# A change to a kernel

A Trainium2 kernel in raw Bass. Each change is traced through the code before it is run; then its result is given, and at the end why.

## The inputs

From the reference program:

~~~python
kernel_name = 'mk_xattn_seq_d1_seqx_r2_e184a8'
~~~

The reference program's inputs, by name, type and shape:

~~~text
x: float32 [2, 2048, 640]
ctx_2048: float32 [2, 154, 1024]
L0_xattn_Wq: float32 [640, 640]
L0_xattn_Wk: float32 [640, 1024]
L0_xattn_Wv: float32 [640, 1024]
L0_xattn_Wk_ip: float32 [640, 1024]
L0_xattn_Wv_ip: float32 [640, 1024]
L0_xattn_Wo: float32 [640, 640]
L0_xattn_bo: float32 [640]
~~~

## The kernel

This version passes the check below.

~~~python
from contextlib import ExitStack
import numpy as np
import concourse.bass as bass
from concourse import mybir
ACT = mybir.ActivationFunctionType
ALU = mybir.AluOpType
AXIS = mybir.AxisListType
F32 = mybir.dt.float32
F32R = mybir.dt.float32r
P = 128
BATCHES, SEQ, C, CTX_C = 2, 2048, 640, 1024
HEADS, KEYS, BRANCHES = 20, 77, 2
D = C // HEADS
SCALE = float(np.float32(1.0) / np.sqrt(np.float32(D)))
GROUP = P // D
GROUPS = C // P
CTX_CHUNKS = CTX_C // P
N = 256
SUB = N // P
TILES = BATCHES * SEQ // N
STEPS = TILES // BATCHES
UNITS = TILES * GROUPS
BLK = BRANCHES * KEYS
BLOCKS = P // D
MAIN = BLOCKS * D
REST = BLK - MAIN
KEY_BLOCKS = BLOCKS + 1
ROWS = GROUP * SUB * BLK
VALUES = 2 * BATCHES
PASSES = 3
STEPS_OF_PRODUCT = PASSES * GROUPS
OUT_LAG = 9
VALUE_LAG = 4
Q_AHEAD = 2
PAIR = 2
WARM_UP = 5
PIECES = [(0, 1), (1, 2), (2, 4), (4, 6), (6, 8)]
DMA = 16
class Unit:
    def __init__(self, t, c):
        carry, c = divmod(c, GROUPS * BATCHES)
        self.t, self.c = t + carry, c
        self.batch, self.g = divmod(c, GROUPS)
        self.slot = c % 2
        self.fixed = isinstance(self.t, int)
    def plus(self, k):
        return Unit(self.t, self.c + k)
    def tile_plus(self, k):
        return Unit(self.t, self.c - self.g + k * GROUPS)
    def number(self, scale=1, plus=0):
        return self.t * (GROUPS * BATCHES * scale) + (self.c * scale + plus)
    def tile(self, scale=1, plus=0):
        return self.t * (BATCHES * scale) + (self.batch * scale + plus)
    def uses_of_slot(self, scale=1):
        return self.t * (GROUPS * BATCHES // 2 * scale) + (self.c // 2 + 1) * scale
    def exists(self):
        return not self.fixed or 0 <= self.t < STEPS
def wait(eng, sem, value):
    if not isinstance(value, int) or value > 0:
        eng.wait_ge(sem, value)
def build(nc, x_d, ctx_d, wq_d, wk_d, wv_d, wo_d, bo_d, out_d):
    with ExitStack() as stack:
        def sbuf(name, shape, dt=F32, scope=stack):
            return scope.enter_context(nc.sbuf_tensor(name, shape, dt))
        def psum(name):
            return stack.enter_context(nc.psum_tensor(name, [P, 512], F32))
        def sem(name):
            return stack.enter_context(nc.semaphore(name))
        wq_hi = sbuf("wq_hi", [P, GROUPS, C], F32R)
        wo_hi = sbuf("wo_hi", [P, GROUPS, C], F32R)
        with ExitStack() as raw:
            wq_raw = sbuf("wq_raw", [P, GROUPS, C], scope=raw)
            wo_raw = sbuf("wo_raw", [P, GROUPS, C], scope=raw)
        wq_lo = sbuf("wq_lo", [P, GROUPS, C], F32R)
        wo_lo = sbuf("wo_lo", [P, GROUPS, C], F32R)
        keys = sbuf("keys", [P, GROUPS, BATCHES, BRANCHES, KEYS])
        v = sbuf("v", [P, GROUPS, VALUES, P])
        v_chan = sbuf("v_chan", [P, GROUPS, BATCHES, BRANCHES * P])
        bo = sbuf("bo", [P, GROUPS])
        ident = sbuf("ident", [P, P])
        x_raw = sbuf("x_raw", [P, GROUPS, N])
        x_hi = sbuf("x_hi", [P, BATCHES, GROUPS, N], F32R)
        x_lo = sbuf("x_lo", [P, BATCHES, GROUPS, N], F32R)
        q = sbuf("q", [P, 2, N])
        row_neg = sbuf("row_neg", [P, GROUP, SUB * BRANCHES])
        row_sum = sbuf("row_sum", [P, GROUP, SUB * BRANCHES])
        row_inv = sbuf("row_inv", [P, 2, GROUP * SUB, BRANCHES])
        probs = sbuf("probs", [P, 2, ROWS + BRANCHES * D])
        turned = sbuf("turned", [P, 2, KEY_BLOCKS, GROUP * SUB, D])
        p_main = sbuf("p_main", [P, 2, BLOCKS, GROUP, SUB, D])
        p_last = sbuf("p_last", [P, 2, BLOCKS, GROUP, SUB, D])
        bounce_d = nc.dram_tensor("bounce_d", (GROUPS, P, KEY_BLOCKS, GROUP * SUB * D), F32, kind="Internal").ap()
        with ExitStack() as before:
            stage = [sbuf(f"stage{i}", [P, CTX_CHUNKS * C], scope=before) for i in range(BRANCHES)]
            ctx = sbuf("ctx", [P, BRANCHES, CTX_CHUNKS, BATCHES, KEYS], scope=before)
        attn_hi = sbuf("attn_hi", [P, BATCHES, GROUPS, N], F32R)
        attn_lo = sbuf("attn_lo", [P, BATCHES, GROUPS, N], F32R)
        res = sbuf("res", [P, GROUPS, N])
        y = sbuf("y", [P, 2, N])
        q_ps = psum("q_ps")
        x_ps = psum("x_ps")
        s_ps = stack.enter_context(nc.psum_tensor("s_ps", [P, GROUP, 512], F32))
        b_ps = [s_ps[:, 0, :], s_ps[:, 1, :]]
        a_ps = [s_ps[:, 2, :], s_ps[:, 3, :]]
        pv_ps = psum("pv_ps")
        v_ps = psum("v_ps")
        x_loaded = sem("x_loaded")
        wq_loaded, wo_loaded = sem("wq_loaded"), sem("wo_loaded")
        bo_loaded = sem("bo_loaded")
        ctx_loaded = [[sem(f"ctx_loaded{br}_{n}") for n in range(len(PIECES))] for br in range(BRANCHES)]
        wk_loaded = [[sem(f"wk_loaded{br}_{n}") for n in range(len(PIECES))] for br in range(BRANCHES)]
        wv_loaded = [[sem(f"wv_loaded{br}_{n}") for n in range(len(PIECES))] for br in range(BRANCHES)]
        wq_hi_done, wq_lo_done = sem("wq_hi_done"), sem("wq_lo_done")
        wo_hi_done, wo_lo_done = sem("wo_hi_done"), sem("wo_lo_done")
        consts = sem("consts")
        k_acc = sem("k_acc")
        k_done = sem("k_done")
        v_acc = sem("v_acc")
        v_kept = [sem(f"v_kept{n}") for n in range(2)]
        v_turned = sem("v_turned")
        v_done = sem("v_done")
        padded = sem("padded")
        x_hi_done, x_lo_done = sem("x_hi_done"), sem("x_lo_done")
        q_acc = sem("q_acc")
        q_done = sem("q_done")
        s_ready = sem("s_ready")
        max_done = sem("max_done")
        direct_done = sem("direct_done")
        sub_done, exp_done = sem("sub_done"), sem("exp_done")
        sum_done, inv_done = sem("sum_done"), sem("inv_done")
        p_done = sem("p_done")
        p_turned = sem("p_turned")
        bounced = [sem(f"bounced{n}") for n in range(2)]
        p_loaded = [sem(f"p_loaded{n}") for n in range(2)]
        pv_ready = [sem(f"pv_ready{n}") for n in range(2)]
        out_ready = sem("out_ready")
        y_done = sem("y_done")
        y_added = sem("y_added")
        last_added = sem("last_added")
        attn_hi_done, attn_lo_done = sem("attn_hi_done"), sem("attn_lo_done")
        res_loaded = [sem(f"res_loaded{m}") for m in range(GROUPS)]
        stored = sem("stored")
        K_ITEMS = BRANCHES * GROUPS
        k_banks = [a_ps, b_ps]
        v_banks = [pv_ps, v_ps]
        turn_banks = [x_ps, pv_ps, v_ps]
        def rows_of(j):
            return slice(j * D, (j + 1) * D)
        def group_cols(g):
            return slice(g // 2 * BATCHES * KEYS, (g // 2 + 1) * BATCHES * KEYS)
        def probs_of(u):
            return probs[:, u.slot, 0:ROWS].rearrange("p (j s n) -> p j s n", j=GROUP, s=SUB)
        def heads_of(half):
            return slice(half * PAIR, (half + 1) * PAIR)
        LAST = Unit(STEPS - 1, GROUPS)
        last_out = [x_ps, s_ps[:, 0, :], s_ps[:, 1, :], s_ps[:, 2, :], s_ps[:, 3, :], q_ps]
        LAST_CHUNKS = [LAST.plus(m) for m in range(-1, GROUPS)]
        def last_place(c):
            return x_raw[:, c.g, :] if c.number() >= LAST.number() else res[:, c.g, :]
        block = stack.enter_context(nc.Block())
        def stages(emit, first=0):
            def pair(t, first=0):
                for c in range(first, GROUPS * BATCHES):
                    emit(Unit(t, c))
            pair(0, first)
            with emit.engine.Fori(1, STEPS - 1) as t:
                pair(t)
            pair(STEPS - 1)
        @block.sync
        def _(sp):
            def pieces(weights, br, loaded, parts=range(len(PIECES)), with_ctx=False):
                w = stage[br][:].rearrange("p (k c) -> p k c", k=CTX_CHUNKS)
                for n in parts:
                    first, end = PIECES[n]
                    if with_ctx:
                        sp.dma_start(ctx[:, br, first:end], ctx_d[:, br, first:end]).then_inc(ctx_loaded[br][n], DMA)
                    sp.dma_start(w[:, first:end], weights[br, :, first:end]).then_inc(loaded[br][n], DMA)
            pieces(wk_d, 0, wk_loaded, with_ctx=True)
            pieces(wk_d, 1, wk_loaded, with_ctx=True)
            sp.wait_ge(k_acc, 1)
            pieces(wv_d, 0, wv_loaded, range(3))
            sp.dma_start(wq_raw[:], wq_d).then_inc(wq_loaded, DMA)
            pieces(wv_d, 0, wv_loaded, range(3, 4))
            sp.dma_start(x_raw[:], x_d[0, 0]).then_inc(x_loaded, DMA)
            pieces(wv_d, 0, wv_loaded, range(4, len(PIECES)))
            sp.dma_start(bo[:], bo_d).then_inc(bo_loaded, DMA)
            sp.wait_ge(k_acc, 2)
            pieces(wv_d, 1, wv_loaded)
            sp.wait_ge(x_lo_done, 1)
            sp.dma_start(x_raw[:], x_d[0, 1]).then_inc(x_loaded, DMA)
            sp.dma_start(wo_raw[:], wo_d).then_inc(wo_loaded, DMA)
            def store(c):
                wait(sp, y_added, c.number(1, 1))
                sp.dma_start(out_d.rearrange("s b p g n -> (s b) p g n")[c.tile(), :, c.g, :],
                             res[:, c.g, :]).then_inc(stored, DMA)
            def load_residual(c):
                wait(sp, stored, c.number(DMA, (1 - GROUPS) * DMA))
                if c.fixed and c.number() == 0:
                    sp.wait_ge(v_acc, BRANCHES)
                sp.dma_start(res[:, c.g, :], x_d[c.t, c.batch, :, c.g, :]).then_inc(res_loaded[c.g], DMA)
            def bounce(u):
                wait(sp, p_turned, u.number(2, 2))
                sp.dma_start(bounce_d[u.g].rearrange("p b n -> p (b n)"),
                             turned[:, u.slot].rearrange("p b q k -> p (b q k)")).then_inc(bounced[u.slot], DMA)
            def load_turned(u):
                uses = u.uses_of_slot(DMA)
                if u.fixed and u.number() == 0:
                    sp.wait_ge(padded, 3)
                wait(sp, pv_ready[u.slot], uses)
                wait(sp, bounced[u.slot], uses)
                for b in range(BLOCKS):
                    sp.dma_start(p_main[rows_of(b), u.slot].rearrange("k a j s n -> k a (j s n)"),
                                 bounce_d[u.g, :, b].rearrange("(a k) n -> k a n", a=BLOCKS)
                                 ).then_inc(p_loaded[u.slot], DMA)
                sp.dma_start(p_last[0:REST, u.slot].rearrange("k a j s n -> k a (j s n)"),
                             bounce_d[u.g, :, BLOCKS].rearrange("(a k) n -> k a n", a=BLOCKS)[0:REST]
                             ).then_inc(p_loaded[u.slot], DMA)
            def emit(u):
                ahead, old, new = u.tile_plus(2), u.plus(-OUT_LAG - 1), u.plus(GROUPS - OUT_LAG - 2)
                if u.plus(-1).exists():
                    bounce(u.plus(-1))
                if u.plus(-2).exists():
                    load_turned(u.plus(-2))
                if new.exists() and not (new.fixed and new.number() >= LAST.number()):
                    load_residual(new)
                if old.exists():
                    store(old)
                if u.g == 2 and ahead.exists():
                    wait(sp, x_lo_done, u.tile(1, 2))
                    sp.dma_start(x_raw[:], x_d[ahead.t, ahead.batch]).then_inc(x_loaded, DMA)
            emit.engine = sp
            stages(emit)
            final = LAST.plus(GROUPS - 1)
            load_residual(LAST.plus(-1))
            bounce(final)
            for u in (final.plus(-1), final):
                load_turned(u)
            for m in range(-5, -1):
                store(LAST.plus(m))
            for n, c in enumerate(LAST_CHUNKS):
                sp.wait_ge(last_added, n + 1)
                sp.dma_start(out_d[c.t, c.batch, :, c.g, :], last_place(c)).then_inc(stored, DMA)
            sp.wait_ge(stored, TILES * GROUPS * DMA)
        @block.gpsimd
        def _(pool):
            nc.gpsimd.memset(ident[:], 0.0).then_inc(consts, 1)
            pool.wait_ge(consts, 1)
            nc.gpsimd.affine_select(out=ident[:], in_=ident[:], compare_op=ALU.not_equal, fill=1.0, base=0,
                                    pattern=[[-1, P]], channel_multiplier=1).then_inc(consts, 1)
            nc.gpsimd.memset(v_chan[:, :, :, BLK:], 0.0).then_inc(padded, 1)
            nc.gpsimd.memset(probs[:, :, ROWS:], 0.0).then_inc(padded, 1)
            nc.gpsimd.memset(p_last[:], 0.0).then_inc(padded, 1)
            def split_x(u):
                wait(pool, x_hi_done, u.tile(1, 1))
                nc.gpsimd.tensor_tensor(x_lo[:, u.batch], x_raw[:], x_hi[:, u.batch].bitcast(F32),
                                        ALU.subtract).then_inc(x_lo_done, 1)
            def normalise(u):
                wait(pool, inv_done, u.number(1, 1))
                rows = probs_of(u).rearrange("p j s n -> p (j s) n")
                for br, keys in enumerate((slice(0, KEYS), slice(KEYS, BLK))):
                    size = keys.stop - keys.start
                    nc.gpsimd.tensor_tensor(rows[:, :, keys], rows[:, :, keys], row_inv[:, u.slot, :, br].unsqueeze(2)
                                            .broadcast_to([P, GROUP * SUB, size]), ALU.mult).then_inc(p_done, 1)
            def add_residual(c):
                wait(pool, y_done, c.number(1, 1))
                wait(pool, res_loaded[c.g], c.tile(DMA, DMA))
                nc.gpsimd.tensor_tensor(res[:, c.g, :], y[:, c.slot, :], res[:, c.g, :], ALU.add).then_inc(y_added, 1)
            def emit(u):
                ahead, last, chunk = u.tile_plus(1), u.plus(-1), u.plus(-OUT_LAG - 1)
                if last.exists():
                    normalise(last)
                if chunk.exists():
                    add_residual(chunk)
                if u.g == 1 and ahead.exists() and not (u.fixed and u.number() == 1):
                    split_x(ahead)
            split_x(Unit(0, 0))
            split_x(Unit(0, GROUPS))
            emit.engine = pool
            stages(emit)
            normalise(LAST.plus(GROUPS - 1))
            for m in range(-5, -1):
                add_residual(LAST.plus(m))
        @block.scalar
        def _(act):
            def keep_q(u):
                wait(act, q_acc, u.number(1, 1))
                nc.scalar.activation(q[:, u.slot, :], q_ps[:, 0:N], ACT.Copy).then_inc(q_done, 1)
            def exp_direct(u, heads):
                if heads[0] == 0:
                    wait(act, max_done, u.number(2, 1))
                for j in heads:
                    rows = probs_of(u)[:, j].rearrange("p s n -> p (s n)")
                    for i in range(SUB * BRANCHES):
                        cols = slice(i * KEYS, (i + 1) * KEYS)
                        done = nc.scalar.activation(rows[:, cols], s_ps[:, j, cols], ACT.Exp,
                                                    bias=row_neg[:, j, i:i + 1], accum_out=row_sum[:, j, i:i + 1])
                if heads[-1] == PAIR - 1:
                    done.then_inc(direct_done, 1)
            def exp(u):
                wait(act, sub_done, u.number(1, 1))
                rows = probs_of(u)[:, heads_of(1)]
                nc.scalar.activation(rows, rows, ACT.Exp).then_inc(exp_done, 1)
            def exps(u):
                exp_direct(u, range(0, 1))
                exp(u)
                exp_direct(u, range(1, PAIR))
            def split_x(u):
                wait(act, x_loaded, u.tile(DMA, DMA))
                wait(act, q_acc, u.number(1, -GROUPS))
                nc.scalar.activation(x_hi[:, u.batch], x_raw[:], ACT.Copy).then_inc(x_hi_done, 1)
            def add_bias(c):
                wait(act, out_ready, c.number(1, 1))
                wait(act, y_added, c.number(1, -1))
                nc.scalar.activation(y[:, c.slot, :], x_ps[:, 0:N], ACT.Identity, bias=bo[:, c.g:c.g + 1]).then_inc(y_done, 1)
            def attn_high(u):
                wait(act, pv_ready[u.slot], u.plus(2).uses_of_slot(DMA))
                nc.scalar.activation(attn_hi[:, u.batch, u.g, :], pv_ps[:, 0:N], ACT.Copy).then_inc(attn_hi_done, 1)
            def emit(u):
                ahead, nxt = u.tile_plus(2), u.plus(Q_AHEAD)
                chunk = u.plus(-OUT_LAG)
                exps(u)
                if u.plus(-VALUE_LAG).exists():
                    attn_high(u.plus(-VALUE_LAG))
                if nxt.exists():
                    keep_q(nxt)
                if chunk.exists():
                    add_bias(chunk)
                if u.g == GROUPS - 1 and ahead.exists():
                    split_x(ahead)
            def weight_high(hi, raw, loaded, done):
                act.wait_ge(loaded, DMA)
                nc.scalar.activation(hi, raw, ACT.Copy).then_inc(done, 1)
            def keep_keys(item):
                br, g = divmod(item, GROUPS)
                act.wait_ge(k_acc, br + 1)
                nc.scalar.activation(keys[:, g, :, br, :],
                                     k_banks[br][g % 2][:, group_cols(g)].rearrange("p (b n) -> p b n", b=BATCHES),
                                     ACT.Copy, scale=SCALE).then_inc(k_done, 1)
            def keep_v(br):
                act.wait_ge(v_acc, br + 1)
                nc.scalar.activation(v_chan[:, 0::2, :, br * KEYS:(br + 1) * KEYS],
                                     v_banks[0][:, 0:3 * BATCHES * KEYS].rearrange("p (g b n) -> p g b n", g=3, b=BATCHES),
                                     ACT.Copy).then_inc(v_kept[0], 1)
            def place_v(g):
                act.wait_ge(v_turned, g + 1)
                nc.scalar.activation(v[:, g], turn_banks[g % 3][:].rearrange("p (i c) -> p i c", i=VALUES),
                                     ACT.Copy).then_inc(v_done, 1)
            act.wait_ge(consts, 2)
            for item in range(K_ITEMS):
                keep_keys(item)
            weight_high(wq_hi[:], wq_raw[:], wq_loaded, wq_hi_done)
            split_x(Unit(0, 0))
            keep_v(0)
            keep_q(Unit(0, 0))
            exps(Unit(0, 0))
            keep_q(Unit(0, 1))
            split_x(Unit(0, GROUPS))
            for k in range(3):
                weight_high(wo_hi[:, k], wo_raw[:, k], wo_loaded, wo_hi_done)
            keep_v(1)
            exps(Unit(0, 1))
            keep_q(Unit(0, 2))
            for g in range(GROUPS):
                place_v(g)
            keep_q(Unit(0, 3))
            for k in range(3, GROUPS):
                weight_high(wo_hi[:, k], wo_raw[:, k], wo_loaded, wo_hi_done)
            act.wait_ge(bo_loaded, DMA)
            emit.engine = act
            stages(emit, 2)
            final = LAST.plus(GROUPS - 1)
            add_bias(LAST.plus(-4))
            attn_high(final.plus(-3))
            add_bias(LAST.plus(-3))
            attn_high(final.plus(-2))
            add_bias(LAST.plus(-2))
            attn_high(final.plus(-1))
            attn_high(final)
        @block.vector
        def _(dve):
            dve.wait_ge(consts, 2)
            def weight_low(hi, raw, lo, hi_done, count, done):
                dve.wait_ge(hi_done, count)
                nc.vector.tensor_tensor(lo, raw, hi.bitcast(F32), ALU.subtract).then_inc(done, 1)
            def by_row(scores):
                return scores.rearrange("p j (q n) -> p j q n", n=KEYS)
            def find_max(u, half):
                if half == 0:
                    wait(dve, s_ready, u.number(1, 1))
                nc.vector.tensor_reduce(row_neg[:, heads_of(half)], by_row(s_ps[:, heads_of(half), 0:SUB * BLK]),
                                        AXIS.X, ALU.max, negate=True).then_inc(max_done, 1)
            def take_max(u):
                wait(dve, max_done, u.number(2, 2))
                heads = heads_of(1)
                nc.vector.tensor_tensor(by_row(probs_of(u)[:, heads].rearrange("p j s n -> p j (s n)")),
                                        by_row(s_ps[:, heads, 0:SUB * BLK]),
                                        row_neg[:, heads].unsqueeze(3).broadcast_to([P, PAIR, SUB * BRANCHES, KEYS]),
                                        ALU.add).then_inc(sub_done, 1)
            def turn(u, part):
                wait(dve, p_done, u.number(BRANCHES, part + 1))
                if part == 0:
                    wait(dve, bounced[u.slot], u.plus(-2).uses_of_slot(DMA))
                first, end = ((0, 2), (2, KEY_BLOCKS))[part]
                rows = probs[:, u.slot, first * D:first * D + ROWS].rearrange("p (q n) -> p q n", n=BLK)
                nc.vector.transpose(turned[:, u.slot, first:end],
                                    rows[:, :, 0:(end - first) * D].rearrange("p q (b k) -> p b q k", k=D)
                                    ).then_inc(p_turned, 1)
            def invert(u):
                wait(dve, exp_done, u.number(1, 1))
                nc.vector.tensor_reduce(row_sum[:, heads_of(1)],
                                        by_row(probs_of(u)[:, heads_of(1)].rearrange("p j s n -> p j (s n)")),
                                        AXIS.X, ALU.add).then_inc(sum_done, 1)
                wait(dve, sum_done, u.number(1, 1))
                wait(dve, direct_done, u.number(1, 1))
                nc.vector.reciprocal(row_inv[:, u.slot].rearrange("p (j s) r -> p j (s r)", j=GROUP), row_sum[:]).then_inc(inv_done, 1)
            def attn_low(u):
                wait(dve, attn_hi_done, u.number(1, 1))
                nc.vector.tensor_tensor(attn_lo[:, u.batch, u.g, :], pv_ps[:, 0:N],
                                        attn_hi[:, u.batch, u.g, :].bitcast(F32), ALU.subtract).then_inc(attn_lo_done, 1)
            def finish_last(n):
                c = LAST_CHUNKS[n]
                dve.wait_ge(out_ready, c.number(1, 1))
                if c.number() < LAST.number():
                    dve.wait_ge(res_loaded[c.g], c.tile(DMA, DMA))
                nc.vector.scalar_tensor_tensor(out=last_place(c), in0=last_out[n][:, 0:N], scalar=bo[:, c.g:c.g + 1],
                                               in1=last_place(c), op0=ALU.add, op1=ALU.add).then_inc(last_added, 1)
            def emit(u):
                for half in range(2):
                    find_max(u, half)
                take_max(u)
                if u.plus(-1).exists():
                    for part in range(BRANCHES):
                        turn(u.plus(-1), part)
                invert(u)
                if u.plus(-VALUE_LAG).exists():
                    attn_low(u.plus(-VALUE_LAG))
            def low_weights(first, end):
                for k in range(first, end):
                    weight_low(wo_hi[:, k], wo_raw[:, k], wo_lo[:, k], wo_hi_done, k + 1, wo_lo_done)
            def keep_v(br):
                dve.wait_ge(v_acc, br + 1)
                nc.vector.tensor_copy(v_chan[:, 1::2, :, br * KEYS:(br + 1) * KEYS],
                                      v_banks[1][:, 0:2 * BATCHES * KEYS].rearrange("p (g b n) -> p g b n", g=2, b=BATCHES)
                                      ).then_inc(v_kept[1], 1)
            weight_low(wq_hi[:], wq_raw[:], wq_lo[:], wq_hi_done, 1, wq_lo_done)
            keep_v(0)
            emit(Unit(0, 0))
            low_weights(0, 3)
            keep_v(1)
            emit(Unit(0, 1))
            low_weights(3, GROUPS)
            dve.wait_ge(bo_loaded, DMA)
            emit.engine = dve
            stages(emit, 2)
            final = LAST.plus(GROUPS - 1)
            for part in range(BRANCHES):
                turn(final, part)
            for m in (-3, -2):
                attn_low(final.plus(m))
            finish_last(0)
            attn_low(final.plus(-1))
            attn_low(final)
            for n in range(1, len(LAST_CHUNKS)):
                finish_last(n)
        @block.tensor
        def _(pe):
            LAST_CHUNK = PASSES * (GROUPS - 1)
            def product_step(n, out, hi, lo, moving_hi, moving_lo):
                kind, k = divmod(n, GROUPS - 1) if n < LAST_CHUNK else (n - LAST_CHUNK, GROUPS - 1)
                return nc.tensor.matmul(out, (lo if kind == 1 else hi)(k), (moving_lo if kind == 2 else moving_hi)(k),
                                        start=(n == 0), stop=(n == STEPS_OF_PRODUCT - 1), skip_group_check=True)
            def project_q(u, first=0, end=STEPS_OF_PRODUCT):
                if not u.exists():
                    return
                cols = slice(u.g * P, (u.g + 1) * P)
                if first == 0:
                    if u.g == 0:
                        wait(pe, x_lo_done, u.tile(1, 1))
                    wait(pe, q_done, u.number())
                for n in range(first, end):
                    done = product_step(n, q_ps[:, 0:N], lambda k: wq_hi[:, k, cols], lambda k: wq_lo[:, k, cols],
                                        lambda k: x_hi[:, u.batch, k, :], lambda k: x_lo[:, u.batch, k, :])
                if end == STEPS_OF_PRODUCT:
                    done.then_inc(q_acc, 1)
            def scores(u):
                wait(pe, q_done, u.number(1, 1))
                wait(pe, direct_done, u.number())
                wait(pe, sub_done, u.number())
                for s in range(SUB):
                    for j in range(GROUP):
                        done = nc.tensor.matmul(s_ps[:, j, s * BLK:(s + 1) * BLK],
                                                q[rows_of(j), u.slot, s * P:(s + 1) * P],
                                                keys[rows_of(j), u.g, u.batch].rearrange("p r n -> p (r n)"),
                                                start=True, stop=True, skip_group_check=True)
                done.then_inc(s_ready, 1)
            def weigh_values(u):
                wait(pe, p_loaded[u.slot], u.uses_of_slot(KEY_BLOCKS * DMA))
                wait(pe, attn_lo_done, u.number())
                for part, p in enumerate((p_main, p_last)):
                    for j in range(GROUP):
                        done = nc.tensor.matmul(pv_ps[rows_of(j), 0:N].rearrange("c (s a k) -> c a s k", s=SUB, a=BLOCKS),
                                                v[:, u.g, part * BATCHES + u.batch, rows_of(j)], p[:, u.slot, :, j],
                                                start=(part == 0), stop=(part == 1), skip_group_check=True)
                done.then_inc(pv_ready[u.slot], DMA)
            def project_out(c, first=0, end=STEPS_OF_PRODUCT):
                if first == 0:
                    wait(pe, y_done, c.number())
                out_chunk(c, x_ps, first, end)
            def out_chunk(c, bank, first=0, end=STEPS_OF_PRODUCT):
                cols = slice(c.g * P, (c.g + 1) * P)
                for n in range(first, end):
                    if c.g == 0 and n == 0:
                        wait(pe, attn_hi_done, c.number(1, GROUPS - 1))
                    if c.g == 0 and n == 2 * (GROUPS - 1):
                        wait(pe, attn_lo_done, c.number(1, GROUPS - 1))
                    if c.g == 0 and n == LAST_CHUNK:
                        wait(pe, attn_hi_done, c.number(1, GROUPS))
                    if c.g == 0 and n == STEPS_OF_PRODUCT - 1:
                        wait(pe, attn_lo_done, c.number(1, GROUPS))
                    done = product_step(n, bank[:, 0:N], lambda k: wo_hi[:, k, cols], lambda k: wo_lo[:, k, cols],
                                        lambda k: attn_hi[:, c.batch, k, :], lambda k: attn_lo[:, c.batch, k, :])
                if end == STEPS_OF_PRODUCT:
                    done.then_inc(out_ready, 1)
            def end_last_tiles():
                final = LAST.plus(GROUPS - 1)
                chunks = [(bank[:, 0:N], slice(m * P, (m + 1) * P)) for m, bank in enumerate(last_out[1:])]
                def grow(k, some=chunks):
                    pe.wait_ge(attn_hi_done, LAST.number(1, k + 1))
                    for out, cols in some:
                        for w in (wo_hi, wo_lo):
                            nc.tensor.matmul(out, w[:, k, cols], attn_hi[:, LAST.batch, k, :],
                                             start=(k == 0 and w is wo_hi), stop=False, skip_group_check=True)
                    pe.wait_ge(attn_lo_done, LAST.number(1, k + 1))
                    for out, cols in some:
                        done = nc.tensor.matmul(out, wo_hi[:, k, cols], attn_lo[:, LAST.batch, k, :], start=False,
                                                stop=(k == GROUPS - 1), skip_group_check=True)
                    if k == GROUPS - 1:
                        done.then_inc(out_ready, 1)
                project_out(LAST.plus(-4))
                weigh_values(final.plus(-3))
                project_out(LAST.plus(-3))
                weigh_values(final.plus(-2))
                project_out(LAST.plus(-2))
                pe.wait_ge(y_done, LAST.number(1, -1))
                out_chunk(LAST_CHUNKS[0], x_ps)
                pe.wait_ge(direct_done, UNITS)
                pe.wait_ge(sub_done, UNITS)
                grow(0)
                grow(1)
                weigh_values(final.plus(-1))
                grow(2)
                grow(3)
                weigh_values(final)
                for chunk in chunks:
                    grow(GROUPS - 1, [chunk])
            def emit(u):
                chunk = u.plus(-OUT_LAG)
                scores(u)
                if u.plus(-VALUE_LAG).exists():
                    weigh_values(u.plus(-VALUE_LAG))
                if u.plus(Q_AHEAD).exists():
                    project_q(u.plus(Q_AHEAD))
                if chunk.exists():
                    project_out(chunk)
                if u.fixed and u.number() == OUT_LAG - 1:
                    pe.wait_ge(wo_lo_done, GROUPS)
            def project_ctx(banks, weights_loaded, br, chunks, done_sem):
                w = stage[br][:].rearrange("p (k c) -> p k c", k=CTX_CHUNKS)
                for k in chunks:
                    for n, (first, _) in enumerate(PIECES):
                        if k == first:
                            pe.wait_ge(ctx_loaded[br][n], DMA)
                            pe.wait_ge(weights_loaded[br][n], DMA)
                    for g in range(GROUPS):
                        done = nc.tensor.matmul(banks[g % 2][:, group_cols(g)], w[:, k, g * P:(g + 1) * P],
                                                ctx[:, br, k].rearrange("p b n -> p (b n)"), start=(k == 0 and g < 2),
                                                stop=(k == CTX_CHUNKS - 1), skip_group_check=True)
                    if k == CTX_CHUNKS - 1:
                        done.then_inc(done_sem, 1)
            def turn_v(g):
                if g == 0:
                    pe.wait_ge(padded, 1)
                    for n in range(2):
                        pe.wait_ge(v_kept[n], BRANCHES)
                if g >= 3:
                    pe.wait_ge(v_done, g - 2)
                bank = turn_banks[g % 3]
                for b in range(BATCHES):
                    nc.tensor.transpose(bank[:, b * P:(b + 1) * P],
                                        v_chan[:, g, b, 0:P], ident[:])
                for b in range(BATCHES):
                    done = nc.tensor.transpose(bank[:, (BATCHES + b) * P:(BATCHES + b + 1) * P],
                                               v_chan[:, g, b, P:], ident[:])
                done.then_inc(v_turned, 1)
            pe.wait_ge(consts, 2)
            for _ in range(WARM_UP):
                done = nc.tensor.matmul(x_ps[:, 0:P], ident[:], ident[:], start=True, stop=True)
            for n in range(2):
                done = nc.tensor.matmul(x_ps[:, 0:P], ident[:], ident[:], start=True, stop=True)
                done.then_inc(pv_ready[n], DMA)
            for br in range(BRANCHES):
                project_ctx(k_banks[br], wk_loaded, br, range(CTX_CHUNKS), k_acc)
            project_ctx(v_banks, wv_loaded, 0, range(CTX_CHUNKS), v_acc)
            pe.wait_ge(k_done, K_ITEMS)
            first = Unit(0, 0)
            def project_ip_values(first_chunk, end):
                project_ctx(v_banks, wv_loaded, 1, range(first_chunk, end), v_acc)
            for n in range(2):
                pe.wait_ge(v_kept[n], 1)
            project_ip_values(0, 2)
            pe.wait_ge(wq_lo_done, 1)
            project_q(first)
            project_ip_values(2, 3)
            scores(first)
            project_ip_values(3, 5)
            project_q(first.plus(1))
            project_ip_values(5, CTX_CHUNKS)
            scores(first.plus(1))
            project_q(first.plus(2))
            for g in range(GROUPS):
                turn_v(g)
            project_q(first.plus(3))
            pe.wait_ge(v_done, GROUPS)
            emit.engine = pe
            stages(emit, 2)
            end_last_tiles()
def kernel(x, ctx_2048, L0_xattn_Wq, L0_xattn_Wk, L0_xattn_Wv, L0_xattn_Wk_ip, L0_xattn_Wv_ip, L0_xattn_Wo, L0_xattn_bo):
    import concourse.bacc as bacc
    from concourse.bass_utils import run_bass_kernel_spmd
    def chunked(w):
        w = np.asarray(w)
        return np.ascontiguousarray(w.T.reshape(w.shape[1] // P, P, w.shape[0]).transpose(1, 0, 2))
    x = np.asarray(x)
    ctx = np.asarray(ctx_2048)
    arrays = {
        "x_in": np.ascontiguousarray(x.reshape(BATCHES, STEPS, N, GROUPS, P).transpose(1, 0, 4, 3, 2)),
        "ctx_in": np.ascontiguousarray(ctx.reshape(BATCHES, BRANCHES, KEYS, CTX_CHUNKS, P).transpose(4, 1, 3, 0, 2)),
        "wq_in": chunked(L0_xattn_Wq),
        "wk_in": np.stack([chunked(L0_xattn_Wk), chunked(L0_xattn_Wk_ip)]),
        "wv_in": np.stack([chunked(L0_xattn_Wv), chunked(L0_xattn_Wv_ip)]),
        "wo_in": chunked(L0_xattn_Wo),
        "bo_in": np.ascontiguousarray(np.asarray(L0_xattn_bo).reshape(GROUPS, P).T),
    }
    nc = bacc.Bacc("TRN2", target_bir_lowering=False, num_devices=1)
    args = [nc.dram_tensor(name, a.shape, mybir.dt.from_np(a.dtype), kind="ExternalInput").ap()
            for name, a in arrays.items()]
    out = nc.dram_tensor("y_out", (STEPS, BATCHES, P, GROUPS, N), F32, kind="ExternalOutput").ap()
    build(nc, *args, out)
    y = run_bass_kernel_spmd(nc, [arrays], core_ids=[0]).results[0]["y_out"]
    return np.ascontiguousarray(y.transpose(1, 0, 4, 3, 2)).reshape(BATCHES, SEQ, C)
~~~

## The check

Each version is built for the chip and then run in the instruction-level simulator with its race detector on. The run must end, and the outputs must be finite and agree with the reference within bounds. A version can fail by a data race, a semaphore race, a deadlock, NaN or inf, wrong values, a read of memory that it has not written, or a refusal by the build. The simulator fills memory that was never written with NaN and refuses most reads of bytes that still belong to an earlier tile. The race detector takes semaphore waits and drains, with what follows from them, as order. Queue order serves between TensorE's matmuls and transposes, except in the row-tile case below; on another engine it does not order a compute instruction's write after an earlier compute instruction's read, whatever the distance. It also counts as data races, when nothing orders them, two engines on one PSUM bank and 32-partition quadrant, reads included; two matmuls from different row tiles of one tiling mode into one bank and quadrant; and two Pool instructions in which different Q7 cores both read or both write the same 16 partitions, the cores being counted from each operand's start partition. A wait on an engine's compute instruction covers its earlier compute instructions. Most reads of SBUF or PSUM bytes last written under another tensor's name are refused, padding included.

## Change 1, to the kernel above

~~~diff
--- before.py
+++ after.py
@@ -30,10 +30,12 @@
 PASSES = 3
 STEPS_OF_PRODUCT = PASSES * GROUPS
 OUT_LAG = 9
-VALUE_LAG = 4
+VALUE_LAG = 5
 Q_AHEAD = 2
 PAIR = 2
 WARM_UP = 5
+X_HIGH = [[(1, 3)], [(1, 4)], [], [(2, 0), (2, 1)], [(2, 2)]]
+X_LOW = [[(1, 2)], [(1, 3)], [(1, 4)], [], [(2, 0), (2, 1)]]
 PIECES = [(0, 1), (1, 2), (2, 4), (4, 6), (6, 8)]
 DMA = 16
 class Unit:
@@ -104,7 +106,8 @@
         a_ps = [s_ps[:, 2, :], s_ps[:, 3, :]]
         pv_ps = psum("pv_ps")
         v_ps = psum("v_ps")
-        x_loaded = sem("x_loaded")
+        x_first = sem("x_first")
+        x_loaded = [sem(f"x_loaded{k}") for k in range(GROUPS)]
         wq_loaded, wo_loaded = sem("wq_loaded"), sem("wo_loaded")
         bo_loaded = sem("bo_loaded")
         ctx_loaded = [[sem(f"ctx_loaded{br}_{n}") for n in range(len(PIECES))] for br in range(BRANCHES)]
@@ -181,13 +184,13 @@
             pieces(wv_d, 0, wv_loaded, range(3))
             sp.dma_start(wq_raw[:], wq_d).then_inc(wq_loaded, DMA)
             pieces(wv_d, 0, wv_loaded, range(3, 4))
-            sp.dma_start(x_raw[:], x_d[0, 0]).then_inc(x_loaded, DMA)
+            sp.dma_start(x_raw[:], x_d[0, 0]).then_inc(x_first, DMA)
             pieces(wv_d, 0, wv_loaded, range(4, len(PIECES)))
             sp.dma_start(bo[:], bo_d).then_inc(bo_loaded, DMA)
             sp.wait_ge(k_acc, 2)
             pieces(wv_d, 1, wv_loaded)
-            sp.wait_ge(x_lo_done, 1)
-            sp.dma_start(x_raw[:], x_d[0, 1]).then_inc(x_loaded, DMA)
+            sp.wait_ge(x_lo_done, GROUPS)
+            sp.dma_start(x_raw[:], x_d[0, 1]).then_inc(x_first, DMA)
             sp.dma_start(wo_raw[:], wo_d).then_inc(wo_loaded, DMA)
             def store(c):
                 wait(sp, y_added, c.number(1, 1))
@@ -208,33 +211,32 @@
                     sp.wait_ge(padded, 3)
                 wait(sp, pv_ready[u.slot], uses)
                 wait(sp, bounced[u.slot], uses)
-                for b in range(BLOCKS):
-                    sp.dma_start(p_main[rows_of(b), u.slot].rearrange("k a j s n -> k a (j s n)"),
-                                 bounce_d[u.g, :, b].rearrange("(a k) n -> k a n", a=BLOCKS)
+                for b in range(KEY_BLOCKS):
+                    to = p_main[rows_of(b), u.slot] if b < BLOCKS else p_last[0:REST, u.slot]
+                    sp.dma_start(to.rearrange("k a j s n -> k a (j s n)"),
+                                 bounce_d[u.g, :, b].rearrange("(a k) n -> k a n", a=BLOCKS)[0:min(D, BLK - b * D)]
                                  ).then_inc(p_loaded[u.slot], DMA)
-                sp.dma_start(p_last[0:REST, u.slot].rearrange("k a j s n -> k a (j s n)"),
-                             bounce_d[u.g, :, BLOCKS].rearrange("(a k) n -> k a n", a=BLOCKS)[0:REST]
-                             ).then_inc(p_loaded[u.slot], DMA)
             def emit(u):
                 ahead, old, new = u.tile_plus(2), u.plus(-OUT_LAG - 1), u.plus(GROUPS - OUT_LAG - 2)
+                if u.plus(-3).exists():
+                    load_turned(u.plus(-3))
                 if u.plus(-1).exists():
                     bounce(u.plus(-1))
-                if u.plus(-2).exists():
-                    load_turned(u.plus(-2))
                 if new.exists() and not (new.fixed and new.number() >= LAST.number()):
                     load_residual(new)
                 if old.exists():
                     store(old)
-                if u.g == 2 and ahead.exists():
-                    wait(sp, x_lo_done, u.tile(1, 2))
-                    sp.dma_start(x_raw[:], x_d[ahead.t, ahead.batch]).then_inc(x_loaded, DMA)
+                if ahead.exists():
+                    wait(sp, x_lo_done, u.tile(GROUPS, GROUPS + u.g + 1))
+                    sp.dma_start(x_raw[:, u.g, :], x_d[ahead.t, ahead.batch, :, u.g, :]).then_inc(x_loaded[u.g], DMA)
             emit.engine = sp
             stages(emit)
             final = LAST.plus(GROUPS - 1)
-            load_residual(LAST.plus(-1))
+            load_turned(final.plus(-2))
             bounce(final)
             for u in (final.plus(-1), final):
                 load_turned(u)
+            load_residual(LAST.plus(-1))
             for m in range(-5, -1):
                 store(LAST.plus(m))
             for n, c in enumerate(LAST_CHUNKS):
@@ -251,8 +253,12 @@
             nc.gpsimd.memset(probs[:, :, ROWS:], 0.0).then_inc(padded, 1)
             nc.gpsimd.memset(p_last[:], 0.0).then_inc(padded, 1)
             def split_x(u):
-                wait(pool, x_hi_done, u.tile(1, 1))
+                wait(pool, x_hi_done, u.tile(GROUPS, GROUPS))
                 nc.gpsimd.tensor_tensor(x_lo[:, u.batch], x_raw[:], x_hi[:, u.batch].bitcast(F32),
+                                        ALU.subtract).then_inc(x_lo_done, GROUPS)
+            def split_x_chunk(u, k):
+                wait(pool, x_hi_done, u.tile(GROUPS, k + 1))
+                nc.gpsimd.tensor_tensor(x_lo[:, u.batch, k], x_raw[:, k], x_hi[:, u.batch, k].bitcast(F32),
                                         ALU.subtract).then_inc(x_lo_done, 1)
             def normalise(u):
                 wait(pool, inv_done, u.number(1, 1))
@@ -266,13 +272,15 @@
                 wait(pool, res_loaded[c.g], c.tile(DMA, DMA))
                 nc.gpsimd.tensor_tensor(res[:, c.g, :], y[:, c.slot, :], res[:, c.g, :], ALU.add).then_inc(y_added, 1)
             def emit(u):
-                ahead, last, chunk = u.tile_plus(1), u.plus(-1), u.plus(-OUT_LAG - 1)
+                last, chunk = u.plus(-1), u.plus(-OUT_LAG - 1)
                 if last.exists():
                     normalise(last)
                 if chunk.exists():
                     add_residual(chunk)
-                if u.g == 1 and ahead.exists() and not (u.fixed and u.number() == 1):
-                    split_x(ahead)
+                for later, k in X_LOW[u.g]:
+                    tile = u.tile_plus(later)
+                    if tile.exists() and not (tile.fixed and tile.number() < 2 * GROUPS):
+                        split_x_chunk(tile, k)
             split_x(Unit(0, 0))
             split_x(Unit(0, GROUPS))
             emit.engine = pool
@@ -303,11 +311,17 @@
             def exps(u):
                 exp_direct(u, range(0, 1))
                 exp(u)
+                if u.plus(-VALUE_LAG).exists():
+                    attn_high(u.plus(-VALUE_LAG))
                 exp_direct(u, range(1, PAIR))
             def split_x(u):
-                wait(act, x_loaded, u.tile(DMA, DMA))
-                wait(act, q_acc, u.number(1, -GROUPS))
-                nc.scalar.activation(x_hi[:, u.batch], x_raw[:], ACT.Copy).then_inc(x_hi_done, 1)
+                wait(act, x_first, u.tile(DMA, DMA))
+                nc.scalar.activation(x_hi[:, u.batch], x_raw[:], ACT.Copy).then_inc(x_hi_done, GROUPS)
+            def split_x_chunk(u, k):
+                wait(act, x_loaded[k], u.tile(DMA, -DMA))
+                if k == 0:
+                    wait(act, q_acc, u.number(1, -GROUPS))
+                nc.scalar.activation(x_hi[:, u.batch, k], x_raw[:, k], ACT.Copy).then_inc(x_hi_done, 1)
             def add_bias(c):
                 wait(act, out_ready, c.number(1, 1))
                 wait(act, y_added, c.number(1, -1))
@@ -316,17 +330,17 @@
                 wait(act, pv_ready[u.slot], u.plus(2).uses_of_slot(DMA))
                 nc.scalar.activation(attn_hi[:, u.batch, u.g, :], pv_ps[:, 0:N], ACT.Copy).then_inc(attn_hi_done, 1)
             def emit(u):
-                ahead, nxt = u.tile_plus(2), u.plus(Q_AHEAD)
+                nxt = u.plus(Q_AHEAD)
                 chunk = u.plus(-OUT_LAG)
                 exps(u)
-                if u.plus(-VALUE_LAG).exists():
-                    attn_high(u.plus(-VALUE_LAG))
                 if nxt.exists():
                     keep_q(nxt)
                 if chunk.exists():
                     add_bias(chunk)
-                if u.g == GROUPS - 1 and ahead.exists():
-                    split_x(ahead)
+                for later, k in X_HIGH[u.g]:
+                    tile = u.tile_plus(later)
+                    if tile.exists() and not (tile.fixed and tile.number() < 2 * GROUPS):
+                        split_x_chunk(tile, k)
             def weight_high(hi, raw, loaded, done):
                 act.wait_ge(loaded, DMA)
                 nc.scalar.activation(hi, raw, ACT.Copy).then_inc(done, 1)
@@ -369,6 +383,7 @@
             emit.engine = act
             stages(emit, 2)
             final = LAST.plus(GROUPS - 1)
+            attn_high(final.plus(-4))
             add_bias(LAST.plus(-4))
             attn_high(final.plus(-3))
             add_bias(LAST.plus(-3))
@@ -431,9 +446,9 @@
                 if u.plus(-1).exists():
                     for part in range(BRANCHES):
                         turn(u.plus(-1), part)
-                invert(u)
                 if u.plus(-VALUE_LAG).exists():
                     attn_low(u.plus(-VALUE_LAG))
+                invert(u)
             def low_weights(first, end):
                 for k in range(first, end):
                     weight_low(wo_hi[:, k], wo_raw[:, k], wo_lo[:, k], wo_hi_done, k + 1, wo_lo_done)
@@ -455,7 +470,7 @@
             final = LAST.plus(GROUPS - 1)
             for part in range(BRANCHES):
                 turn(final, part)
-            for m in (-3, -2):
+            for m in (-4, -3, -2):
                 attn_low(final.plus(m))
             finish_last(0)
             attn_low(final.plus(-1))
@@ -475,7 +490,7 @@
                 cols = slice(u.g * P, (u.g + 1) * P)
                 if first == 0:
                     if u.g == 0:
-                        wait(pe, x_lo_done, u.tile(1, 1))
+                        wait(pe, x_lo_done, u.tile(GROUPS, GROUPS))
                     wait(pe, q_done, u.number())
                 for n in range(first, end):
                     done = product_step(n, q_ps[:, 0:N], lambda k: wq_hi[:, k, cols], lambda k: wq_lo[:, k, cols],
@@ -536,6 +551,7 @@
                                                 stop=(k == GROUPS - 1), skip_group_check=True)
                     if k == GROUPS - 1:
                         done.then_inc(out_ready, 1)
+                weigh_values(final.plus(-4))
                 project_out(LAST.plus(-4))
                 weigh_values(final.plus(-3))
                 project_out(LAST.plus(-3))
~~~

### Trace

**1. The diff by hunk.**
- Constants: VALUE_LAG 4→5; tables X_HIGH and X_LOW are added.
- Semaphores: `x_first`, plus five `x_loaded[k]`.
- SP prologue: tiles 0 and 1 load on `x_first`, with the wait changed to `x_lo_done` 5.
- SP `load_turned`: one loop over KEY_BLOCKS.
- SP `emit`: `load_turned(u-3)` before `bounce(u-1)`; one x chunk load per unit.
- SP tail: `load_turned(final-2)` added; the load of residual 74 moved later.
- Pool: `split_x` adds 5; `split_x_chunk` follows X_LOW.
- ACT: `attn_high(u-5)` inside `exps`; chunked x_hi; tail `attn_high(final-4)`.
- DVE: `attn_low` before `invert`; tail -4.
- PE: `x_lo_done` target in fives; tail `weigh_values(final-4)`.

**2. Prologue counts of x.** ACT `split_x` waits `x_first` 16, then 32, and adds 5 each time. Pool waits `x_hi_done` 5, then 10, and `x_lo_done` goes 5, 10. SP loads tile 1 after `x_lo_done` 5, so both reads of `x_raw` are over, and the two increments of `x_first` are ordered. The dropped `q_acc` wait had values -5 and 0, which `wait` skipped anyway. An engine increment above 1 already occurs in this kernel: matmuls add DMA to `pv_ready`.

**3. Steady loads of x.** At tile T, unit g, SP waits `x_lo_done` for 5T+5+g+1, which is chunk g of tile T+1. Pool made it after `x_hi_done`, so ACT's read is over too. For T=0, g=0 the value is 6, met by 10. ACT waits `x_loaded[k]` at 16·tile-16, which is 16 for tile 2, its first load. Each later load of chunk k follows the Pool read, itself behind the earlier wait. No two increments of one `x_loaded[k]` are in flight together.

**4. Are all chunks covered, in order?** For tile T+2, ACT does chunks 0,1 at g=3, 2 at g=4, 3 at the next g=0 and 4 at g=1. Pool does each one unit later. SP issued them at g=0,1,2,3,4 of tile T, ahead of each use. The `number() < 2*GROUPS` test skips tiles 0 and 1 only. ACT starts its `stages` at unit 2, and the skipped units 0 and 1 would name tile 1 only. First real work is ACT unit 3, tile 2. In the last trip (t=6), `tile_plus(2)` gives t=7; at t=7 the second tile finds nothing. At t=7, c<5, chunks 2,3,4 of tile 15 are completed. PE needs tile T+2 in `project_q` at T+1, g=3; Pool finished at g=2.

**5. Are x_hi and x_lo overwritten too early?** Chunk 0 of tile T waits `q_acc` 5(T-1), the last reader of tile T-2. Chunks 1 to 4 follow on ACT behind that wait. Pool's `x_lo` write waits `x_hi_done`, so it inherits the order. ACT at unit 5T'+3 has already met `q_acc` for unit 5T'+5 through `keep_q`, so the wait cannot block.

**6. p_main and bounced.** `load_turned(u-3)` waits `pv_ready` for unit u-5, issued by PE in `emit(u)`. `weigh_values(u-5)` needs `p_loaded` from SP `emit(u-2)` and `attn_lo_done` from DVE `emit(u-1)`. No loop closes. Could `bounced[slot]` mix two uses? `bounce(u-1)` shares a slot with u-3, whose `load_turned` waits before it in the same emit; the new order keeps one increment at a time.

**7. bounce_d reuse.** `bounce(u+5)` rewrites row g in SP `emit(u+6)`. `load_turned(u+2)` in `emit(u+5)` waited on `weigh_values(u)`, which waited `p_loaded` of unit u. The reads have ended. In the tail, `bounce(79)` rewrites unit 74's row; `load_turned(77)`, before it, waits `weigh_values(75)`, later than 74. Ordered.

**8. load_turned rewrite.** BLK=154, so the row counts are 32,32,32,32 and 26, which is REST. `p_last[0:REST]` is reached at b=4, and five increments give 80 = KEY_BLOCKS·DMA.

**9. attn buffers.** `attn_high(u-5)` replaces unit u-15. With g=0 the readers are chunks u-15 to u-11; ACT met `out_ready` for u-10 in `emit(u-1)`. `attn_low` follows through `attn_hi_done`. `project_out(u-9)` with g=0 needs units through u-5, weighed earlier in the same PE emit; `attn_high(u-5)` needs `exp(u)`, hence `sub_done` from `take_max(u)`, which DVE issues before any turn. The margin is exact and sufficient.

**10. DVE reorder.** `invert(u)` still precedes `find_max(u+1)`, so ACT's next `row_sum` writes, behind `max_done`, follow the reciprocal. Before `attn_low(u-5)`, `turn(u-1)` needs Pool `normalise(u-1)`; Pool's previous emit needs `y_done` and `x_hi_done` from ACT `emit(u-2)`. That is earlier work. `pv_ps` passes PE, ACT, DVE, PE through `pv_ready`, `attn_hi_done`, `attn_lo_done`, so no bank overlap arises.

**11. Tail.** Final is 79. `emit(79)` weighs 74; the tails then do 75, 76, 77, 78, 79 on PE, ACT and DVE alike. SP: load 77 (needs weigh 75), bounce 79, load 78 (needs 76), load 79 (needs 77), residual 74. Weigh 77 follows `project_out(72)`, which needs `y_done` 72, `add_bias(71)`, and `y_added` 70 from residual 69. Each comes without residual 74.
Does `finish_last(0)` block SP's late load? `attn_low(77)` is before it, as is `turn` of 79, and load 79 needs weigh 77 and bounce 79, so residual 74 is issued. Its `stored` target 70·16 equals the stores 0 to 69 already issued. `add_bias(73)` needs `y_added` 72, from residuals 70 and 71 loaded in units 76 and 77. Weigh 79 needs `attn_lo` 79, after `finish_last(0)`, free by then.

**12. x_raw at the end.** `last_place` uses `x_raw` for tile 15; its chunk loads were waited by ACT, and PE waited `x_lo_done` 80 before the product. Those bytes are written and quiet.

**13. Legality and space.** New slices are [P, N], on SBUF, with operands starting at partition 0; no SBUF tensor is added. Semaphores grow by five to about 83, under the 256 on the core, of which some are reserved.

**14. Weighing.** No fault was found. The riskiest change is the later load and weigh chain, closed by `wait(sp, pv_ready[u.slot], uses)` placed ahead of `bounce(u.plus(-1))`. The forecast is a pass.

Verdict before the run: it passes the check (chance of passing: 90 in 100).

### Result

The version passed the check. It also gave the right result on a Trainium2 chip.

## Why change 1 passed

A near version deadlocked:

~~~text
DeadlockException: Deadlock detected!
simulate(): machine quiescent with 43 timeline(s) still parked — deadlock:
  core 0 I-1040: parked on SemWait { wait: SyncWait { sync_type: semaphore, id: 172, ant_name: Some("y_done"), wait_mode: sem_ge_imm, wait_value: Some(73), wait_reg: None }, receive_overhead_ns: 8 }
  core 0 I-1758: parked on SemWait { wait: SyncWait { sync_type: semaphore, id: 169, ant_name: Some("pv_ready0"), wait_mode: sem_ge_imm, wait_value: Some(640), wait_reg: None }, receive_overhead_ns: 8 }
[cut]
~~~

From that version to this one:

~~~diff
--- before.py
+++ after.py
@@ -233,6 +233,7 @@
             stages(emit)
             final = LAST.plus(GROUPS - 1)
+            load_turned(final.plus(-2))
             bounce(final)
-            for u in (final.plus(-2), final.plus(-1), final):
+            for u in (final.plus(-1), final):
                 load_turned(u)
             load_residual(LAST.plus(-1))
@@ -383,4 +384,5 @@
             stages(emit, 2)
             final = LAST.plus(GROUPS - 1)
+            attn_high(final.plus(-4))
             add_bias(LAST.plus(-4))
             attn_high(final.plus(-3))
@@ -469,5 +471,5 @@
             for part in range(BRANCHES):
                 turn(final, part)
-            for m in (-3, -2):
+            for m in (-4, -3, -2):
                 attn_low(final.plus(m))
             finish_last(0)
@@ -550,4 +552,5 @@
                     if k == GROUPS - 1:
                         done.then_inc(out_ready, 1)
+                weigh_values(final.plus(-4))
                 project_out(LAST.plus(-4))
                 weigh_values(final.plus(-3))
~~~

`VALUE_LAG = 5` makes the last `emit`, for unit 79, weigh unit 74. The tail must therefore handle 75 to 79 on PE, ACT and DVE. `weigh_values(final.plus(-4))`, `attn_high(final.plus(-4))` and `m in (-4, -3, -2)` supply unit 75.

The near version lacks those three. Its PE would reach `weigh_values` for unit 76 and need `attn_lo_done` 76, while DVE's last `attn_low`, for unit 74, leaves it at 75. ACT, after `add_bias` for chunk 71, waits in `attn_high` for unit 76 on `pv_ready0` 640, which only that PE step would bring. This matches the message. `y_done` 73 is likely Pool's `add_residual` for chunk 72, since PE never gets as far as `project_out` for 73. SP also lacks its count: `load_turned` for unit 77 needs `pv_ready1` at 624, and the units through 73 give 608.

The rule comes from the code: these semaphores count units, so one skipped unit starves every later target. The near version also issues `bounce(final)` before the load of unit 77, whose slot shares `bounced[1]`. That order alone was not run; this version loads 77 first.

The trace in hindsight. The forecast was right. Step 11 decided it, by listing units 75 to 79 on PE, ACT and DVE and following residual 74, `y_done` and `y_added` to the end. Step 6 notes that `load_turned` stands before `bounce` in the same emit. Step 14 names the load and weigh chain rather than the added unit 75, but step 11 closes that risk. The result settles for this kernel that adding GROUPS at once to `x_hi_done` and `x_lo_done` is accepted, and that the new order in the tail ends, in the simulator and on the chip.

To carry over. When a pipeline lag grows by one, count the units that the last `emit` leaves over and check that the tail of every engine covers each of them, since semaphores that count units starve on a single gap. Check too, where a wait counts only the earlier use of a shared semaphore, that the next DMA on it is not issued while that earlier use can still be in flight.
